# A change to a kernel

A Trainium2 kernel in raw Bass. Each change is traced through the code before it is run; then its result is given, and at the end why.

## The inputs

From the reference program:

~~~python
kernel_name = 'mk_perceiver_d1_seqx_r4_2daf17'
~~~

The reference program's inputs, by name, type and shape:

~~~text
x: float32 [64, 32, 256]
ctx_1024: float32 [64, 257, 256]
L0_xattn_Wq: float32 [256, 256]
L0_xattn_bq: float32 [256]
L0_xattn_Wk: float32 [256, 256]
L0_xattn_bk: float32 [256]
L0_xattn_Wv: float32 [256, 256]
L0_xattn_bv: float32 [256]
L0_xattn_Wr: float32 [256, 256]
L0_xattn_br: float32 [256]
L0_attn_W_q: float32 [32, 256]
L0_attn_W_k: float32 [32, 256]
L0_attn_gain: float32 [256]
L0_attn_bias: float32 [256]
L0_attn_log_mix: float32 []
L0_attn_log_scale: float32 []
L0_ffn_Wr: float32 [256, 8]
L0_ffn_W1: float32 [8, 256, 1024]
L0_ffn_b1: float32 [8, 1024]
L0_ffn_W2: float32 [8, 1024, 256]
L0_ffn_b2: float32 [8, 256]
~~~

## The kernel

This version passes the check below. Parts that the changes do not touch are left out, as marked.

~~~python
from contextlib import ExitStack
import numpy as np
import concourse.bass as bass
from concourse import mybir
F32 = mybir.dt.float32
BF16 = mybir.dt.bfloat16
I32 = mybir.dt.int32
ALU = mybir.AluOpType
ACT = mybir.ActivationFunctionType
AX = mybir.AxisListType
B, T, D, C = 64, 32, 256, 257
P = 128
DC = D // P
TOK = B * T
# ... lines 15 to 20 left out
H = 32
NBLK = TOK // P + E - 1
VALUES = 6
TOP = 8
EPS = 1e-5
INV_2PI = float(1.0 / (2.0 * np.pi))
TWO_PI = 6.283185
ROUND = float(3 << 22)
# ... lines 29 to 34 left out
def at_least(eng, sem, count):
    if not isinstance(count, int) or count > 0:
# ... lines 37 to 39 left out
def in_register(eng, count):
    return count if isinstance(count, int) else eng.to_reg(count)
def upto(value, most):
    return min(value, most) if isinstance(value, int) else value
def groups(k, parity, behind):
    g = 2 * k + parity - behind
    if isinstance(g, int) and not 0 <= g < NG:
        return None
    return g, (parity - behind) % 2, k + (parity - behind) // 2
# ... lines 49 to 65 left out
def perceiver_layer(nc, a, out):
    ctx = ExitStack()
    with ctx:
# ... lines 69 to 101 left out
        Wk, WkT, Wr = (room(DC * D).rearrange("p (c n) -> p c n", c=DC) for _ in range(3))
        Wkr = sb("Wkr", [P, DC, D])
# ... lines 104 to 106 left out
        bk = sb("bk", [P, DC])
        br = sb("br", [P, DC])
        bkr = sb("bkr", [P, DC])
        bv = sb("bv", [P, D])
        Wqk = sb("Wqk", [2 * H, D])
        WqkT = sb("WqkT", [P, DC, 2 * H])
# ... lines 113 to 117 left out
        logs = sb("logs", [P, 2])
        sc = sb("sc", [P, 12])
        b_parts = sb("b_parts", [P, F + D], BF16)
        last_rows = spare[0:B, D:2 * D]
        last_T, last_turns, last_frac = (spare[:, 2 * D + i * P:2 * D + (i + 1) * P].rearrange("p (c n) -> p c n", c=DC)
                                         for i in range(3))
        khat_last = sb("khat_last", [P, DC, B])
# ... lines 125 to 142 left out
        qB = sb("qB", [H, P])
        kB = sb("kB", [H, P])
# ... lines 145 to 202 left out
        b4, b5, b6, b7 = ps("b4"), ps("b5"), ps("b6"), ps("b7")
        p_score = b4[:, 0:C]
        p_pT = b4[:, 0:CF]
        p_attT = b4[:, 0:P]
        p_oT = b4[:, 0:D]
        p_xnT = b5[:, 0:D]
        p_sim = b5[:, 0:P]
        p_scoreB = b5[:, 0:P]
        p_msg = b5[:, 0:D]
        p_hT = b6[:, 0:D]
        p_qk = b6[0:2 * H, 0:P]
        p_q = b6[:, 0:D]
        p_a = b6[:, 0:D]
        p_o = b7[:, 0:D]
        p_xn3T = b7[:, 0:D]
# ... lines 218 to 224 stand in the diff
            st1_r mv1_r ve1_r rs1_r xn_r xb_r xnT_tr xnT_cp qproj q_r
            scoresA nmaxA_r probsA rsumA_r last_r pT_tr pT_cp pv o_r oT_tr oT_cp aproj x1_r
            st2_r mv2_r ve2_r rs2_r h_r hg_m hg_r hT_tr hT_cp sim_mm qk_mm qk_cp
            simm_r top_r marked_r pick_r base_r scoreB_mm selected nmaxB_r
            probsB rsumB_r att_r attT_tr attT_cp msg_mm ymsg_r y_r gelu_r x2_r
            st3_r mv3_r ve3_r rs3_r xn3_r xn3T_tr xn3T_cp route_mm logits_r
            route route_exp rank_mm in_blk_r in_lane_r in_values_r slot_mm token_r expert_r in_at_r x2_at_r out_at_r
            f_sel_r f_inT_tr f_inT_cp f_h_mm f_gelu f_hT_tr f_hT0_cp f_hT1_cp f_y_mm f_y_cp""".split()
        S = {n: sem(n) for n in names}
# ... lines 234 to 246 left out
        def col(v):
            return v.rearrange("(c p) -> p c", p=P)
        def rows(w):
            return w.rearrange("(c p) n -> p c n", p=P)
# ... lines 251 to 253 left out
        def _(pool):
            n = [0]
            def made(ins):
                n[0] += 1
                ins.then_inc(S["consts"], 1)
                pool.wait_ge(S["consts"], n[0])
            def keep(t, pattern, base, mult, cmp, fill):
                made(pool.affine_select(t, t, pattern, cmp, fill, base=base, channel_multiplier=mult))
            def rstd(g, mv, ve, rs, mv_r, ve_r, rs_r):
                count = in_register(pool, g + 1)
                settle(pool, S["consts"])
                pool.wait_ge(S[mv_r], count)
                pool.tensor_scalar(ve[:], mv[:, 1:2], EPS, None, ALU.add).then_inc(S[ve_r], 1)
                pool.wait_ge(S[ve_r], g + 1)
                pool.tensor_tensor(rs[:], ve[:], minus_half[:], ALU.pow).then_inc(S[rs_r], 1)
            def add_bv(g):
                pool.wait_ge(S["xn_r"], g + 1)
                pool.tensor_tensor(group_of(X, g), group_of(X, g), bv[:], ALU.add).then_inc(S["xb_r"], 1)
# ... lines 272 to 299 left out
            pool.wait_ge(S["w_ld"], 16 * W_LOADS)
            add_bv(0)
            def late_constants():
                pool.wait_ge(S["scal_dve"], 3)
                pool.tensor_scalar(gain_msg[:], gain, sc[:, 3:4], None, ALU.mult).then_inc(S["gains"], 1)
                pool.tensor_scalar(gain_self[:], gain, sc[:, 2:3], None, ALU.mult).then_inc(S["gains"], 1)
                for t, start, fill in ((causal, 0.0, LOWEST), (pickable, PICKED, 1.0), (unpicked, UNPICKED, OUTSIDE)):
                    v = t[:].rearrange("p (j n) -> p j n", j=BG)
                    made(pool.memset(t[:], start))
                    keep(v, [[-T, BG], [0, T]], 0, 1, ALU.is_ge, fill)
                    keep(v, [[T, BG], [0, T]], T - 1, -1, ALU.is_ge, fill)
                    if t is not unpicked:
                        keep(v, [[-T, BG], [-1, T]], 0, 1, ALU.is_gt, fill)
                made_at["masks"] = n[0]
# ... lines 314 to 327 stand in the diff
                    g, b, _ = two
                    count = in_register(pool, g - 1)
                    settle(pool, S["consts"])
                    at_least(pool, S["probsB"], count)
                    pool.tensor_copy(scoreB[:, b, :], unpicked[:]).then_inc(S["base_r"], 1)
                if coming:
                    rstd(coming[0], mv1, ve1, rs1, "mv1_r", "ve1_r", "rs1_r")
                if one:
                    g, b, q = one
                    counts = [in_register(pool, n) for n in (g + 1, 16 * BG * (q + 1))]
                    settle(pool, S["consts"])
# ... lines 339 to 341 left out
                    pool.tensor_scalar(o_norm[:], ctx_last[:, b, :], probs[:, CF:C], rsumA[:, 0:1], ALU.mult, ALU.mult
                                       ).then_inc(S["last_r"], 1)
                if four:
                    rstd(four[0], mv3, ve3, rs3, "mv3_r", "ve3_r", "rs3_r")
                if coming:
                    add_bv(coming[0])
                if two:
                    g, b, _ = two
                    pool.wait_ge(S["h_r"], g + 1)
                    at_least(pool, S["y_r"], g - 1)
# ... lines 352 to 358 stand in the diff
                gs = slice(half * NG // 2, (half + 1) * NG // 2)
                pool.wait_ge(S["in_blk_r"], half + 1)
                for i in (0, 1, 3, 4, 5):
                    pool.tensor_tensor(in_blk[:, gs, i, :], in_blk[:, gs, 2, :],
                                       values[:, gs, i:i + 1].to_broadcast([P, NG // 2, NBLK]), ALU.mult
                                       ).then_inc(S["in_values_r"], 1)
            def next_in(j, b):
                count = in_register(pool, j - 1)
                settle(pool, S["consts"])
# ... lines 368 to 370 left out
                settle(pool, S["consts"])
# ... lines 372 to 375 left out
            def next_x2(j, b):
                count = in_register(pool, j - 1)
                settle(pool, S["consts"])
# ... lines 379 to 381 left out
                settle(pool, S["consts"])
# ... lines 383 to 386 left out
            def store(j, b):
                count = in_register(pool, j + 1)
                settle(pool, S["consts"])
# ... lines 390 to 392 left out
                settle(pool, S["consts"])
# ... lines 394 to 397 left out
            def block_io(j, b, k):
                more = not isinstance(j, int)
# ... lines 400 to 418 left out
        def _(sp):
            def load_ctx(g, b):
                for i in range(CC):
                    sp.dma_start(ctx_rows[b][:, :, i, :],
                                 c_in[bass.ds(g * BG, BG), i * P:(i + 1) * P, :].rearrange("j p d -> p j d")
                                 ).then_inc(ctx_ld[b], 16)
            def load_last(g, b):
                for j in range(BG):
# ... lines 427 to 433 stand in the diff
            sp.wait_ge(S["w_ld"], 16 * W_LOADS)
            for g in range(2):
                load_last(g, g)
            sp.dma_start(X[:, 2:NG, :], x_v[:, 2:NG, :]).then_inc(S["xrest_ld"], 16)
            sp.wait_ge(S["consts"], made_at["bias_rows"])
            for i in range(3):
                at = slice(32 * i, 32 * i + E)
                sp.dma_start(bias_rows[at, 0:F], a["L0_ffn_b1"]).then_inc(S["bias_ld"], 16)
                sp.dma_start(bias_rows[at, F:F + D], a["L0_ffn_b2"]).then_inc(S["bias_ld"], 16)
            def load_w1(e):
                sp.dma_start(W1[:, bass.ds(e, 1)].rearrange("p e c f -> p (e c) f"),
                             a["L0_ffn_W1"][bass.ds(e, 1)].rearrange("e (c p) f -> p (e c) f", p=P)
                             ).then_inc(S["w1_ld"], 16)
            def keep(g, b):
                sp.wait_ge(S["xn3_r"], g + 1)
                sp.dma_start(xn3_dram[bass.ds(g * P, P), :], xn3[:, b, :]).then_inc(kept[b], 16)
                sp.dma_start(x2_dram[bass.ds(g * P, P), :], group_of(X, g)).then_inc(kept[b], 16)
            def next_group(g, b):
                sp.wait_ge(S["pv"], g - 1)
                load_ctx(g, b)
                sp.wait_ge(S["last_r"], g - 1)
                load_last(g, b)
                if not isinstance(g, int) or g >= 5:
# ... lines 457 to 461 left out
            with sp.Fori(PEELED // 2, NG // 2) as k:
# ... lines 463 to 468 left out
            sp.wait_ge(S["pv"], NG)
            sp.wait_ge(S["bias_split"], 6)
            for e in range(E):
                sp.dma_start(w2[:, e], rows(a["L0_ffn_W2"][e])).then_inc(S["w2_ld"], 16)
# ... lines 473 to 476 left out
        def _(v):
            def stats(g, st, st_r):
                v.bn_stats(st[:], group_of(X, g)).then_inc(S[st_r], 1)
            def moments(g, st, mv, st_r, mv_r):
                count = in_register(v, g + 1)
                settle(v, S["consts"])
                v.wait_ge(S[st_r], count)
                v.bn_aggr(mv[:], st[:]).then_inc(S[mv_r], 1)
            def normal(g, dst, mv, rs, rs_r, done):
                v.wait_ge(S[rs_r], g + 1)
                v.tensor_scalar(dst, group_of(X, g), mv[:, 0:1], rs[:, 0:1], ALU.subtract, ALU.mult
                                ).then_inc(S[done], 1)
            def stats_x(g):
                if isinstance(g, int) and g in (0, 2):
                    v.wait_ge(S["x_ld" if g == 0 else "xrest_ld"], 16)
                settle(v, S["consts"])
                at_least(v, S["rs1_r"], g)
                stats(g, st1, "st1_r")
            def normal_x(g, b):
                at_least(v, S["xnT_tr"], g - 1)
                normal(g, xn[:, b, :], mv1, rs1, "rs1_r", "xn_r")
            v.wait_ge(S["wkT_tr"], 1)
            v.tensor_copy(WkT.rearrange("p c n -> p (c n)"), pT[0][:]).then_inc(S["wkT_cp"], 1)
            stats_x(0)
            moments(0, st1, mv1, "st1_r", "mv1_r")
# ... lines 502 to 537 stand in the diff
                at_least(v, S["khat_r"], 4 * g + u - 1)
                v.tensor_scalar(frac[b], turns[b], ROUND, ROUND, ALU.add, ALU.subtract).then_inc(S["whole_r"], 1)
            def fraction(g, u):
                b = u % 2
                v.wait_ge(S["whole_r"], 4 * g + u + 1)
                v.tensor_tensor(frac[b], turns[b], frac[b], ALU.subtract).then_inc(S["frac_r"], 1)
            def ctx_T_copy(g, half):
                v.wait_ge(S["ctxT_tr"], 4 * g + 2 * half + 1)
                at_least(v, S["kproj"], 4 * g + 2 * half - 2)
                v.tensor_copy(ctx_T[:, 0, half * 512:(half + 1) * 512], pT[0][:]).then_inc(S["ctxT0_cp"], 1)
            def split_biases(third):
                def part(rows, n):
                    v.tensor_copy(b_parts[rows, :], bias_rows[rows, :]).then_inc(S["bias_split"], 1)
                    v.wait_ge(S["bias_split"], n)
                def rest(rows, n):
                    v.tensor_tensor(bias_rows[rows, :], bias_rows[rows, :], b_parts[rows, :], ALU.subtract
                                    ).then_inc(S["bias_split"], 1)
                    v.wait_ge(S["bias_split"], n)
                if third == 0:
                    v.wait_ge(S["bias_ld"], 6 * 16)
# ... lines 558 to 565 left out
            def step(k, parity):
                now, one, two, three, four, coming = (groups(k, parity, n) for n in (0, 1, 2, 3, 4, -1))
                if now:
                    ctx_T_copy(now[0], 0)
                if two:
                    g, b, _ = two
                    settle(v, S["consts"])
                    v.wait_ge(S["x1_r"], g + 1)
                    at_least(v, S["rs2_r"], g)
                    stats(g, st2, "st2_r")
                if now:
                    g, b, _ = now
# ... lines 578 to 583 stand in the diff
                    g, b, _ = four
                    v.wait_ge(S["ymsg_r"], g + 1)
                    v.wait_ge(S["hg_r"], g + 1)
                    at_least(v, S["gelu_r"], g)
                    v.tensor_tensor(y[:], y_msg[:], hg[:, b, :], ALU.add).then_inc(S["y_r"], 1)
                if one:
                    g, b, _ = one
                    v.wait_ge(S["scoresA"], g + 1)
                    v.tensor_reduce(nmaxA[:], p_score, AX.X, ALU.max, negate=True).then_inc(S["nmaxA_r"], 1)
# ... lines 593 to 597 left out
                if three:
                    g, b, _ = three
                    v.wait_ge(S["probsB"], g + 1)
                    v.reciprocal(rsumB[:], sumB[:]).then_inc(S["rsumB_r"], 1)
                if coming:
                    stats_x(coming[0])
                if three:
# ... lines 605 to 607 left out
                    v.tensor_scalar(att[:], expB[:], rsumB[:, 0:1], 0.0, ALU.mult, ALU.max).then_inc(S["att_r"], 1)
                if coming:
                    moments(coming[0], st1, mv1, "st1_r", "mv1_r")
                if one:
                    g, b, _ = one
                    v.wait_ge(S["probsA"], g + 1)
                    v.reciprocal(rsumA[:], sumA[:]).then_inc(S["rsumA_r"], 1)
                if coming:
                    normal_x(coming[0], coming[1])
                if isinstance(k, int) and 1 <= 2 * k + parity <= 3:
                    split_biases(2 * k + parity - 1)
                if four:
                    g, b, _ = four
                    v.wait_ge(S["gelu_r"], g + 1)
                    v.scalar_tensor_tensor(group_of(X, g), gel[:], sc[:, 9:10], group_of(X, g), ALU.mult, ALU.add
                                           ).then_inc(S["x2_r"], 1)
                    settle(v, S["consts"])
# ... lines 625 to 629 left out
                    v.wait_ge(S["pT_tr"], g + 1)
                    at_least(v, S["pv"], g)
                    v.tensor_copy(probsT[:].rearrange("p c n -> p (c n)"), p_pT).then_inc(S["pT_cp"], 1)
                if four:
                    moments(four[0], st3, mv3, "st3_r", "mv3_r")
                if two:
                    g, b, _ = two
                    if isinstance(g, int) and g == 0:
                        v.wait_ge(S["consts"], made_at["masks"])
# ... lines 639 to 644 stand in the diff
                    settle(v, S["consts"])
                    v.wait_ge(S["simm_r"], g + 1)
                    v.max(top8[:], simm[:]).then_inc(S["top_r"], 1)
                if now:
                    fraction(now[0], 0)
                if two:
                    g, b, _ = two
                    settle(v, S["consts"])
                    v.wait_ge(S["top_r"], g + 1)
# ... lines 654 to 668 left out
                if one:
# ... lines 670 to 672 left out
                    v.scalar_tensor_tensor(o_norm[:], p_o, rsumA[:, 0:1], o_norm[:], ALU.mult, ALU.add
                                           ).then_inc(S["o_r"], 1)
                if two:
                    g, b, _ = two
                    settle(v, S["consts"])
# ... lines 678 to 685 left out
                    normal(g, xn3[:, b, :], mv3, rs3, "rs3_r", "xn3_r")
                if two:
                    g, b, _ = two
                    v.wait_ge(S["selected"], g + 1)
                    v.tensor_reduce(nmaxB[:, b:b + 1], scoreB[:, b, :], AX.X, ALU.max, negate=True
                                    ).then_inc(S["nmaxB_r"], 1)
                if one:
                    g, b, _ = one
                    v.wait_ge(S["oT_tr"], g + 1)
# ... lines 695 to 704 stand in the diff
                    v.tensor_tensor(y_msg[:], p_msg, gain_msg[:], ALU.mult).then_inc(S["ymsg_r"], 1)
                if one:
                    g, b, _ = one
                    v.wait_ge(S["aproj"], g + 1)
                    v.wait_ge(S["xb_r"], g + 1)
                    v.tensor_tensor(group_of(X, g), p_a, group_of(X, g), ALU.add).then_inc(S["x1_r"], 1)
                if four:
                    g, b, _ = four
                    v.wait_ge(S["route_mm"], g + 1)
# ... lines 714 to 724 left out
            v.wait_ge(S["consts"], made_at["routing"])
            v.wait_ge(S["logits_r"], NG)
            then(v.tensor_reduce(per_token[:, 0, :], logits[:], AX.X, ALU.max))
            then(v.tensor_tensor(rt[0], logits[:], per_group(per_token[:, 0, :]), ALU.subtract))
# ... lines 729 to 732 left out
            then(v.tensor_tensor(rt[2], rt[0], per_expert(order_w[:]), ALU.mult))
            then(v.tensor_reduce(per_token[:, 0, :], rt[2], AX.X, ALU.max))
            then(v.tensor_tensor(onehot[:], rt[2], per_group(per_token[:, 0, :]), ALU.is_equal))
            then(v.tensor_reduce(starts[:], onehot[:].rearrange("p g e -> p e g"), AX.X, ALU.add))
            then(v.tensor_copy(cnt[:], starts[:]))
            made_at["onehot"] = n[0]
            then(v.tensor_reduce(per_token[:, 1, :], rt[1], AX.X, ALU.add))
            then(v.reciprocal(per_token[:, 0, :], per_token[:, 1, :]))
            then(v.tensor_tensor(p_max[:], per_token[:, 0, :], per_token[:, 2, :], ALU.mult))
            then(v.tensor_copy(values[:, :, 3], p_max[:]))
            then(v.tensor_tensor(p_rest, p_max[:], values[:, :, 3], ALU.subtract))
            then(v.tensor_copy(values[:, :, 4], p_rest))
            then(v.tensor_tensor(p_rest, p_rest, values[:, :, 4], ALU.subtract))
            then(v.tensor_copy(values[:, :, 5], p_rest))
            v.wait_ge(S["rank_mm"], 1)
            then(v.tensor_scalar(blocks_i[:, 0, :], b7[:, 0:E], float(P - 1), None, ALU.add))
            then(v.tensor_scalar(blocks_i[:, 1, :], blocks_i[:, 0, :], 7, None, ALU.logical_shift_right))
            then(v.tensor_copy(blocks[:], blocks_i[:, 1, :]))
            then(v.tensor_tensor_scan(ends[:], one8[:], blocks[:], 0.0, ALU.mult, ALU.add))
            then(v.tensor_tensor(starts[:], ends[:], blocks[:], ALU.subtract))
            then(v.tensor_scalar(starts[:], starts[:], float(P), None, ALU.mult))
            then(v.tensor_tensor(rt[0], b6[:, 0:NG * E].rearrange("p (g e) -> p g e", g=NG),
                                 per_expert(starts[:]), ALU.add))
            then(v.tensor_tensor(rt[2], rt[0], onehot[:], ALU.mult))
            then(v.tensor_reduce(per_token[:, 1, :], rt[2], AX.X, ALU.add))
# ... lines 758 to 760 left out
            then(v.scalar_tensor_tensor(slot_lane, slot_blk, float(-P), per_token[:, 1, :], ALU.mult, ALU.add))
# ... lines 762 to 776 left out
            then(v.tensor_reduce(expert[:], past, AX.X, ALU.add))
# ... lines 778 to 780 left out
            then(v.tensor_copy(by_slot.rearrange("p v n -> p (v n)"), b6[:, 0:VALUES * NBLK]))
            then(v.scalar_tensor_tensor(token[:, 0, :], by_slot[:, 0, :], float(P), by_slot[:, 1, :],
                                        ALU.mult, ALU.add))
            v.tensor_copy(token_i[:, 0, :], token[:, 0, :]).then_inc(S["token_r"], 1)
            then(v.tensor_scalar(token[:, 1, :], by_slot[:, 2, :], -1.0, 1.0, ALU.mult, ALU.add))
            then(v.scalar_tensor_tensor(token[:, 1, :], token[:, 1, :], pad_row[:, 0:1], token[:, 0, :],
                                        ALU.mult, ALU.add))
            v.tensor_copy(token_i[:, 1, :], token[:, 1, :]).then_inc(S["token_r"], 1)
            then(v.tensor_tensor(p_slot[:], by_slot[:, 3, :], by_slot[:, 4, :], ALU.add))
            then(v.tensor_tensor(p_slot[:], p_slot[:], by_slot[:, 5, :], ALU.add))
# ... lines 791 to 798 left out
            def expert_block(j, b, k):
# ... lines 800 to 802 left out
                if not isinstance(j, int) or j + 2 < NBLK:
# ... lines 804 to 807 left out
                v.scalar_tensor_tensor(f_out[:, b, :], p_out[b], p_slot[:, bass.ds(j, 1)], f_x2[:, b, :],
                                       ALU.mult, ALU.add).then_inc(S["f_y_cp"], 1)
                if not isinstance(j, int) or j + 2 < NBLK:
                    select(j + 2, b)
            v.wait_ge(S["expert_r"], 1)
            select(0, 0)
            select(1, 1)
            in_T(0, 0)
            in_T(1, 1)
# ... lines 817 to 824 stand in the diff
            act.dma_start(logs[:, 0:1], a["L0_attn_log_mix"].partition_broadcast(P)).then_inc(S["logs_ld"], 16)
            act.dma_start(logs[:, 1:2], a["L0_attn_log_scale"].partition_broadcast(P)).then_inc(S["logs_ld"], 16)
            act.dma_start(bq[:], col(a["L0_xattn_bq"]), allow_slow_non_contiguous=True).then_inc(S["w_ld"], 16)
            act.dma_start(Wq[:], rows(a["L0_xattn_Wq"])).then_inc(S["w_ld"], 16)
            act.dma_start(bv[:], a["L0_xattn_bv"].partition_broadcast(P)).then_inc(S["w_ld"], 16)
            act.dma_start(gain, a["L0_attn_gain"].partition_broadcast(P)).then_inc(S["w_ld"], 16)
# ... lines 831 to 845 stand in the diff
                act.copy(ctx_T[:, 1, half * 512:(half + 1) * 512], pT[1][:]).then_inc(S["ctxT1_cp"], 1)
            def turn(g, u):
                r = u % 2
                act.wait_ge(S["kproj"], 4 * g + u + 1)
                at_least(act, S["frac_r"], 4 * g + u - 1)
                act.activation(turns[r], pK[r][:], ACT.Identity, bias=bkr[:, r:r + 1]).then_inc(S["turns_r"], 1)
            def sine(g, b, u):
                half, r = u // 2, u % 2
                act.wait_ge(S["frac_r"], 4 * g + u + 1)
# ... lines 855 to 861 stand in the diff
                    ctx_T_copy(now[0], 0)
                if three:
                    g, b, _ = three
                    act.wait_ge(S["nmaxB_r"], g + 1)
                    at_least(act, S["att_r"], g)
                    act.activation(expB[:], scoreB[:, b, :], ACT.Exp, bias=nmaxB[:, b:b + 1], accum_out=sumB[:]
                                   ).then_inc(S["probsB"], 1)
                if one:
# ... lines 870 to 874 left out
                    act.activation(probs[:], p_score, ACT.Exp, bias=nmaxA[:, 0:1], accum_out=sumA[:]
# ... lines 876 to 880 left out
                    act.activation(gel[:], y[:], ACT.Gelu).then_inc(S["gelu_r"], 1)
                if four and now:
                    gelu_y()
                if two:
                    g, b, _ = two
                    act.wait_ge(S["hT_tr"], g + 1)
                    at_least(act, S["qk_mm"], g)
                    act.copy(hT[:].rearrange("p c n -> p (c n)"), p_hT).then_inc(S["hT_cp"], 1)
# ... lines 889 to 894 stand in the diff
                    g, b, _ = two
                    act.wait_ge(S["qk_mm"], g + 1)
                    at_least(act, S["scoreB_mm"], g)
                    act.mul(qB[:], p_qk[0:H, :], float(H ** -0.5)).then_inc(S["qk_cp"], 1)
                    act.copy(kB[:], p_qk[H:2 * H, :]).then_inc(S["qk_cp"], 1)
                if now:
                    g, b, _ = now
                    sine(g, b, 0)
                    ctx_T_copy(g, 1)
                    sine(g, b, 1)
                    if isinstance(g, int) and g == 0:
                        act.wait_ge(S["w_ld"], 16 * W_LOADS)
                    act.wait_ge(S["qproj"], g + 1)
                    at_least(act, S["scoresA"], g)
                    for c in range(DC):
                        act.activation(qT[:, c, :], p_q[:, c * P:(c + 1) * P], ACT.Identity, bias=bq[:, c:c + 1]
                                       ).then_inc(S["q_r"], 1)
                    turn(g, 2)
                    turn(g, 3)
                if four:
                    g, b, _ = four
                    act.wait_ge(S["xn3T_tr"], g + 1)
                    at_least(act, S["route_mm"], g)
                    act.copy(xn3T[:].rearrange("p c n -> p (c n)"), p_xn3T).then_inc(S["xn3T_cp"], 1)
                if now:
# ... lines 920 to 925 stand in the diff
            def gelus(j):
                at_least(act, S["f_hT_tr"], 2 * j)
                for i in range(2):
                    act.wait_ge(S["f_h_mm"], 2 * j + i + 1)
                    act.activation(f_h[:, i * 512:(i + 1) * 512], pK[i][:], ACT.Gelu).then_inc(S["f_gelu"], 1)
            def expert_block(j, b, k):
                act.wait_ge(S["f_hT_tr"], 2 * j + 2)
                at_least(act, S["f_y_mm"], j)
                act.copy(f_hT[:, 512:1024], pT[1][:]).then_inc(S["f_hT1_cp"], 1)
                if not isinstance(j, int) or j + 1 < NBLK:
                    gelus(j + 1)
            gelus(0)
            run_blocks(act, expert_block)
        @block.tensor
        def _(pe):
            def transposed(dst, src, done=None):
                k = src.shape[0]
                ins = pe.transpose(dst, src, ident[0:k, 0:k])
# ... lines 944 to 983 stand in the diff
                    at_least(pe, S["ctxT0_cp" if c == 0 else "ctxT1_cp"], 2 * g + half)
                    for i in range(4):
                        src = ctx_rows[b][:, 2 * half + i // 2, i % 2, c * P:(c + 1) * P]
                        transposed(pT[c][:, i * P:(i + 1) * P], src, "ctxT_tr" if i == 3 else None)
            def ctx_project(g, half, r):
                pe.wait_ge(S["ctxT0_cp"], 2 * g + half + 1)
                pe.wait_ge(S["ctxT1_cp"], 2 * g + half + 1)
                at_least(pe, S["turns_r"], 4 * g + 2 * half + r - 1)
                for c in range(DC):
                    mm = pe.matmul(pK[r][:], Wkr[:, c, r * P:(r + 1) * P],
                                   ctx_T[:, c, half * 512:(half + 1) * 512], start=c == 0, stop=c == DC - 1)
                mm.then_inc(S["kproj"], 1)
            def step(k, parity):
                now, one, two, three, four = (groups(k, parity, n) for n in (0, 1, 2, 3, 4))
# ... lines 998 to 1006 left out
                if one:
                    g, b, _ = one
                    pe.wait_ge(S["khat_r"], 4 * g + 4)
                    pe.wait_ge(S["klast_r"], g + 1)
                    pe.wait_ge(S["q_r"], 2 * g + 2)
                    at_least(pe, S["oT_cp"], g)
                    at_least(pe, S["attT_cp"], g - 2)
                    for r in range(DC):
                        for j in range(BG):
                            mm = pe.matmul(p_score[j * T:(j + 1) * T, :], qT[:, r, j * T:(j + 1) * T],
# ... lines 1017 to 1024 stand in the diff
                    pe.wait_ge(S["x1_r"], g + 1)
                    for c in range(DC):
                        transposed(p_hT[:, c * P:(c + 1) * P], h[:, b, c * P:(c + 1) * P],
# ... lines 1028 to 1033 stand in the diff
                    for c in range(CC):
                        transposed(p_pT[:, c * P:(c + 1) * P], probs[:, c * P:(c + 1) * P],
                                   "pT_tr" if c == CC - 1 else None)
# ... lines 1037 to 1042 stand in the diff
                        mm = pe.matmul(p_sim, hT[:, c, :], hT[:, c, :], start=c == 0, stop=c == DC - 1)
                    mm.then_inc(S["sim_mm"], 1)
                    for c in range(DC):
                        mm = pe.matmul(p_qk, WqkT[:, c, :], hT[:, c, :], start=c == 0, stop=c == DC - 1)
                    mm.then_inc(S["qk_mm"], 1)
# ... lines 1048 to 1053 stand in the diff
                    at_least(pe, S["o_r"], g)
                    at_least(pe, S["logits_r"], g - 3)
                    for c in range(CC):
                        for j in range(BG):
                            mm = pe.matmul(p_o[j * T:(j + 1) * T, :], probsT[:, c, j * T:(j + 1) * T],
                                           ctx_rows[b][:, j, c, :], start=c == 0, stop=c == CC - 1,
                                           skip_group_check=True)
                    mm.then_inc(S["pv"], 1)
                if three:
# ... lines 1063 to 1072 left out
                if now:
                    g, b, _ = now
                    if isinstance(g, int) and g == 0:
                        pe.wait_ge(S["w_ld"], 16 * W_LOADS)
# ... lines 1077 to 1079 left out
                    for r in range(DC):
                        for c in range(DC):
                            mm = pe.matmul(p_q[:, r * P:(r + 1) * P], Wq[:, c, r * P:(r + 1) * P], xnT[:, c, :],
                                           start=c == 0, stop=c == DC - 1)
                    mm.then_inc(S["qproj"], 1)
# ... lines 1085 to 1107 left out
                if one:
# ... lines 1109 to 1112 left out
                    for c in range(DC):
                        mm = pe.matmul(p_a, o_T[:, c, :], Wv[:, c, :], start=c == 0, stop=c == DC - 1)
                    mm.then_inc(S["aproj"], 1)
                if four:
                    g, b, _ = four
                    pe.wait_ge(S["xn3T_cp"], g + 1)
                    for c in range(DC):
                        mm = pe.matmul(p_route, xn3T[:, c, :], Wroute[:, c, :], start=c == 0, stop=c == DC - 1)
                    mm.then_inc(S["route_mm"], 1)
            run_steps(pe, step)
            pe.wait_ge(S["route"], made_at["onehot"])
            pe.matmul(b6[:, 0:NG * E], tri[:], onehot[:].rearrange("p g e -> p (g e)"), start=True, stop=False,
                      skip_group_check=True)
            for g in range(NG - 1):
                later = NG - 1 - g
                pe.matmul(b6[:, (g + 1) * E:NG * E], ones[:],
                          onehot[:, g:g + 1, :].to_broadcast([P, later, E]), start=False, stop=g == NG - 2,
                          skip_group_check=True)
            pe.matmul(b7[:, 0:E], ones[:], cnt[:], start=True, stop=True).then_inc(S["rank_mm"], 1)
            for g in range(NG):
# ... lines 1133 to 1135 left out
                mm = pe.matmul(b6[:, 0:VALUES * NBLK], in_lane[:, g, :],
                               in_blk[:, g].rearrange("p v n -> p (v n)"), start=g == 0, stop=g == NG - 1)
            mm.then_inc(S["slot_mm"], 1)
            def in_T(j, b, k):
                pe.wait_ge(f_in_ld[b], 16 * (k + 1))
                if isinstance(j, int) and j == 0:
# ... lines 1142 to 1148 left out
            def up(j, b, e):
                pe.wait_ge(S["f_inT_cp"], j + 1)
                pe.wait_ge(S["f_sel_r"], j + 1)
                for i in range(2):
                    at_least(pe, S["f_gelu"], 2 * (j - 1) + i + 1)
                    pe.matmul(pK[i][:], f_sel[:, b, :], b_parts[:, i * 512:(i + 1) * 512], start=True, stop=False)
                    for c in range(DC):
                        mm = pe.matmul(pK[i][:], f_inT[:, b, c * P:(c + 1) * P],
                                       W1[:, bass.ds(e, 1), c, i * 512:(i + 1) * 512].rearrange("p o n -> p (o n)"),
                                       start=False, stop=c == DC - 1)
                    mm.then_inc(S["f_h_mm"], 1)
            def expert_block(j, b, k):
                more = not isinstance(j, int)
# ... lines 1162 to 1177 left out
                if not more and j == 0:
                    pe.wait_ge(S["w2_ld"], 16 * E)
# ... lines 1180 to 1182 left out
                for c in range(FC):
                    mm = pe.matmul(acc, f_hT[:, c * P:(c + 1) * P],
                                   w2[:, bass.ds(e, 1), c, :].rearrange("p o n -> p (o n)"),
                                   start=False, stop=c == FC - 1)
                mm.then_inc(S["f_y_mm"], 1)
            in_T(0, 0, 0)
            in_T(1, 1, 0)
            pe.wait_ge(S["w1_ld"], 16 * E)
# ... lines 1191 to 1193 left out
_INS = ["x", "ctx_1024", "L0_xattn_Wq", "L0_xattn_bq", "L0_xattn_Wk", "L0_xattn_bk", "L0_xattn_Wv", "L0_xattn_bv",
        "L0_xattn_Wr", "L0_xattn_br", "L0_attn_W_q", "L0_attn_W_k", "L0_attn_gain", "L0_attn_bias",
        "L0_attn_log_mix", "L0_attn_log_scale", "L0_ffn_Wr", "L0_ffn_W1", "L0_ffn_b1", "L0_ffn_W2", "L0_ffn_b2"]
def kernel(**inputs):
# ... lines 1198 to 1209 left out
    o = nc.dram_tensor("out_0_dram", (B, T, D), F32, kind="ExternalOutput").ap()
# ... lines 1211 to 1213 left out
~~~

## The check

Each version is built for the chip and then run in the instruction-level simulator with its race detector on. The run must end, and the outputs must be finite and agree with the reference within bounds. A version can fail by a data race, a semaphore race, a deadlock, NaN or inf, wrong values, a read of memory that it has not written, or a refusal by the build. The simulator fills memory that was never written with NaN and refuses most reads of bytes that still belong to an earlier tile.

## Change 1, to the kernel above

~~~diff
--- before.py
+++ after.py
@@ -218,7 +218,7 @@
         p_route = b7[:, 0:E]
         p_in = (b6[:, 0:D], b7[:, 0:D])
         p_out = (b4[:, 0:D], b5[:, 0:D])
-        names = """consts wk_ld wqk_ld w_ld x_ld xrest_ld last_ld bias_ld logs_ld w1_ld w2_ld
+        names = """consts wk_ld wr_ld bk_ld wqk_ld w_ld x_ld xrest_ld last_ld bias_ld logs_ld w1_ld w2_ld
             wkT_tr wkT_cp wkr_mm wkr_cp wqkT_tr wqkT_cp bkr_mm bkr_sum bkr_cp lastT_tr lastT_cp lastK_mm
             last_turn last_whole last_fr khat_last_r scal_act scal_dve gains bias_split
             ctxT_tr ctxT0_cp ctxT1_cp kproj turns_r whole_r frac_r khat_r klast_r
@@ -314,14 +314,15 @@
                 pool.wait_ge(S["gains"], 2)
             def step(k, parity):
                 now, one, two, three, four, coming = (groups(k, parity, n) for n in (0, 1, 2, 3, 4, -1))
-                if now:
+                first = isinstance(k, int) and 2 * k + parity == 0
+                def last_key():
                     g, b, _ = now
-                    if isinstance(g, int) and g == 0:
-                        pool.wait_ge(S["khat_last_r"], 1)
                     settle(pool, S["consts"])
                     at_least(pool, S["scoresA"], g - 1)
                     pool.tensor_copy(khat[b][:, :, :, CF], khat_last[:, :, bass.ds(g * BG, BG)]
                                      ).then_inc(S["klast_r"], 1)
+                if now and not first:
+                    last_key()
                 if two:
                     rstd(two[0], mv2, ve2, rs2, "mv2_r", "ve2_r", "rs2_r")
                 if two:
@@ -352,7 +353,9 @@
                     pool.tensor_tensor(hg[:, b, :], h[:, b, :], gain_self[:], ALU.mult).then_inc(S["hg_m"], 1)
                     pool.wait_ge(S["hg_m"], g + 1)
                     pool.tensor_tensor(hg[:, b, :], hg[:, b, :], gbias[:], ALU.add).then_inc(S["hg_r"], 1)
-                if isinstance(k, int) and 2 * k + parity == 0:
+                if first:
+                    pool.wait_ge(S["khat_last_r"], 1)
+                    last_key()
                     late_constants()
             run_steps(pool, step)
             for half in range(2):
@@ -427,7 +430,7 @@
                     sp.dma_start(ctx_last[j * T:(j + 1) * T, b, :],
                                  c_in[bass.ds(g * BG + j, 1), CF, :].to_broadcast([T, D])).then_inc(last_row_ld[b], 16)
             sp.dma_start(Wk, rows(a["L0_xattn_Wk"])).then_inc(S["wk_ld"], 16)
-            sp.dma_start(Wr, rows(a["L0_xattn_Wr"])).then_inc(S["wk_ld"], 16)
+            sp.dma_start(Wr, rows(a["L0_xattn_Wr"])).then_inc(S["wr_ld"], 16)
             load_ctx(0, 0)
             sp.dma_start(last_rows, c_in[:, CF, :]).then_inc(S["last_ld"], 16)
             load_ctx(1, 1)
@@ -502,36 +505,41 @@
             v.wait_ge(S["wkr_mm"], 1)
             v.tensor_scalar(Wkr[:].rearrange("p c n -> p (c n)"), pK[0][:], INV_2PI, None, ALU.mult
                             ).then_inc(S["wkr_cp"], 1)
-            v.wait_ge(S["bkr_mm"], 1)
-            v.tensor_tensor(bkr[:], b4[:, 0:DC], br[:], ALU.add).then_inc(S["bkr_sum"], 1)
-            v.wait_ge(S["bkr_sum"], 1)
-            v.tensor_scalar(bkr[:], bkr[:], INV_2PI, 0.25, ALU.mult, ALU.add).then_inc(S["bkr_cp"], 1)
-            v.wait_ge(S["wqkT_tr"], 1)
-            v.tensor_copy(WqkT[:].rearrange("p c n -> p (c n)"), b5[:, 0:DC * 2 * H]).then_inc(S["wqkT_cp"], 1)
-            v.wait_ge(S["lastT_tr"], 1)
-            v.tensor_copy(last_T.rearrange("p c n -> p (c n)"), b7[:, 0:DC * B]).then_inc(S["lastT_cp"], 1)
             normal_x(0, 0)
-            v.wait_ge(S["lastK_mm"], 1)
-            v.wait_ge(S["bkr_cp"], 1)
-            for r in range(DC):
-                v.tensor_scalar(last_turns[:, r, :], b6[:, r * B:(r + 1) * B], bkr[:, r:r + 1], None, ALU.add
-                                ).then_inc(S["last_turn"], 1)
-            v.wait_ge(S["last_turn"], 2)
-            v.tensor_scalar(last_frac, last_turns, ROUND, ROUND, ALU.add, ALU.subtract
-                            ).then_inc(S["last_whole"], 1)
-            v.wait_ge(S["last_whole"], 1)
-            v.tensor_tensor(last_frac, last_turns, last_frac, ALU.subtract).then_inc(S["last_fr"], 1)
-            v.wait_ge(S["scal_act"], 1)
-            v.tensor_scalar(sc[:, 1:2], sc[:, 0:1], 1.0, None, ALU.add).then_inc(S["scal_dve"], 1)
-            v.wait_ge(S["scal_dve"], 1)
-            v.reciprocal(sc[:, 2:3], sc[:, 1:2]).then_inc(S["scal_dve"], 1)
-            v.wait_ge(S["scal_dve"], 2)
-            v.tensor_scalar(sc[:, 3:4], sc[:, 2:3], -1.0, 1.0, ALU.mult, ALU.add).then_inc(S["scal_dve"], 1)
-            v.tensor_scalar(sc[:, 8:9], logs[:, 1:2], 0.0, 0.01, ALU.max, ALU.add).then_inc(S["scal_dve"], 1)
-            v.wait_ge(S["scal_act"], 4)
-            v.wait_ge(S["scal_dve"], 4)
-            v.tensor_tensor(sc[:, 9:10], sc[:, 7:8], sc[:, 8:9], ALU.add).then_inc(S["scal_dve"], 1)
-            v.wait_ge(S["scal_dve"], 5)
+            def key_bias():
+                v.wait_ge(S["bkr_mm"], 1)
+                v.wait_ge(S["bk_ld"], 2 * 16)
+                v.tensor_tensor(bkr[:], b4[:, 0:DC], br[:], ALU.add).then_inc(S["bkr_sum"], 1)
+                v.wait_ge(S["bkr_sum"], 1)
+                v.tensor_scalar(bkr[:], bkr[:], INV_2PI, 0.25, ALU.mult, ALU.add).then_inc(S["bkr_cp"], 1)
+            def early_copies():
+                v.wait_ge(S["wqkT_tr"], 1)
+                v.wait_ge(S["lastT_tr"], 1)
+                v.tensor_copy(WqkT[:].rearrange("p c n -> p (c n)"), b7[:, 0:DC * 2 * H]).then_inc(S["wqkT_cp"], 1)
+                v.tensor_copy(last_T.rearrange("p c n -> p (c n)"), b7[:, P:P + DC * B]).then_inc(S["lastT_cp"], 1)
+            def last_keys():
+                v.wait_ge(S["lastK_mm"], 1)
+                v.wait_ge(S["bkr_cp"], 1)
+                for r in range(DC):
+                    v.tensor_scalar(last_turns[:, r, :], b4[:, P + r * B:P + (r + 1) * B], bkr[:, r:r + 1], None, ALU.add
+                                    ).then_inc(S["last_turn"], 1)
+                v.wait_ge(S["last_turn"], 2)
+                v.tensor_scalar(last_frac, last_turns, ROUND, ROUND, ALU.add, ALU.subtract
+                                ).then_inc(S["last_whole"], 1)
+                v.wait_ge(S["last_whole"], 1)
+                v.tensor_tensor(last_frac, last_turns, last_frac, ALU.subtract).then_inc(S["last_fr"], 1)
+            def scalars():
+                v.wait_ge(S["scal_act"], 1)
+                v.tensor_scalar(sc[:, 1:2], sc[:, 0:1], 1.0, None, ALU.add).then_inc(S["scal_dve"], 1)
+                v.wait_ge(S["scal_dve"], 1)
+                v.reciprocal(sc[:, 2:3], sc[:, 1:2]).then_inc(S["scal_dve"], 1)
+                v.wait_ge(S["scal_dve"], 2)
+                v.tensor_scalar(sc[:, 3:4], sc[:, 2:3], -1.0, 1.0, ALU.mult, ALU.add).then_inc(S["scal_dve"], 1)
+                v.tensor_scalar(sc[:, 8:9], logs[:, 1:2], 0.0, 0.01, ALU.max, ALU.add).then_inc(S["scal_dve"], 1)
+                v.wait_ge(S["scal_act"], 4)
+                v.wait_ge(S["scal_dve"], 4)
+                v.tensor_tensor(sc[:, 9:10], sc[:, 7:8], sc[:, 8:9], ALU.add).then_inc(S["scal_dve"], 1)
+                v.wait_ge(S["scal_dve"], 5)
             def whole(g, u):
                 b = u % 2
                 v.wait_ge(S["turns_r"], 4 * g + u + 1)
@@ -578,6 +586,8 @@
                     v.wait_ge(S["xnT_tr"], g + 1)
                     at_least(v, S["qproj"], g)
                     v.tensor_copy(xnT[:].rearrange("p c n -> p (c n)"), p_xnT).then_inc(S["xnT_cp"], 1)
+                    if isinstance(g, int) and g == 0:
+                        key_bias()
                 if two:
                     moments(two[0], st2, mv2, "st2_r", "mv2_r")
                 if four:
@@ -639,6 +649,8 @@
                     v.wait_ge(S["sim_mm"], g + 1)
                     v.tensor_tensor(simm[:], p_sim, causal[:], ALU.add).then_inc(S["simm_r"], 1)
                 if now:
+                    if isinstance(now[0], int) and now[0] == 0:
+                        early_copies()
                     whole(now[0], 0)
                 if two:
                     g, b, _ = two
@@ -695,10 +707,14 @@
                     at_least(v, S["aproj"], g)
                     v.tensor_copy(o_T[:].rearrange("p c n -> p (c n)"), p_oT).then_inc(S["oT_cp"], 1)
                 if now:
+                    if isinstance(now[0], int) and now[0] == 0:
+                        last_keys()
                     whole(now[0], 2)
                     fraction(now[0], 2)
                     whole(now[0], 3)
                     fraction(now[0], 3)
+                    if isinstance(now[0], int) and now[0] == 0:
+                        scalars()
                 if three:
                     g, b, _ = three
                     v.wait_ge(S["msg_mm"], g + 1)
@@ -817,8 +833,8 @@
             run_blocks(v, expert_block)
         @block.scalar
         def _(act):
-            act.dma_start(bk[:], col(a["L0_xattn_bk"]), allow_slow_non_contiguous=True).then_inc(S["wk_ld"], 16)
-            act.dma_start(br[:], col(a["L0_xattn_br"]), allow_slow_non_contiguous=True).then_inc(S["wk_ld"], 16)
+            act.dma_start(bk[:], col(a["L0_xattn_bk"]), allow_slow_non_contiguous=True).then_inc(S["bk_ld"], 16)
+            act.dma_start(br[:], col(a["L0_xattn_br"]), allow_slow_non_contiguous=True).then_inc(S["bk_ld"], 16)
             act.dma_start(X[:, 0:2, :], x_v[:, 0:2, :]).then_inc(S["x_ld"], 16)
             act.dma_start(Wqk[0:H, :], a["L0_attn_W_q"]).then_inc(S["wqk_ld"], 16)
             act.dma_start(Wqk[H:2 * H, :], a["L0_attn_W_k"]).then_inc(S["wqk_ld"], 16)
@@ -831,15 +847,16 @@
             act.dma_start(gbias[:], a["L0_attn_bias"].partition_broadcast(P)).then_inc(S["w_ld"], 16)
             act.dma_start(Wv[:], rows(a["L0_xattn_Wv"])).then_inc(S["w_ld"], 16)
             act.dma_start(Wroute[:], rows(a["L0_ffn_Wr"])).then_inc(S["w_ld"], 16)
-            act.wait_ge(S["logs_ld"], 2 * 16)
-            act.activation(sc[:, 0:1], logs[:, 0:1], ACT.Exp, scale=-1.0).then_inc(S["scal_act"], 1)
-            act.activation(sc[:, 5:6], logs[:, 1:2], ACT.Abs).then_inc(S["scal_act"], 1)
-            act.wait_ge(S["scal_act"], 2)
-            act.activation(sc[:, 6:7], sc[:, 5:6], ACT.Exp, scale=-1.0).then_inc(S["scal_act"], 1)
-            act.wait_ge(S["scal_act"], 3)
-            act.activation(sc[:, 7:8], sc[:, 6:7], ACT.Ln, bias=1.0).then_inc(S["scal_act"], 1)
-            act.wait_ge(S["last_fr"], 1)
-            act.activation(khat_last[:], last_frac, ACT.Sin, scale=TWO_PI).then_inc(S["khat_last_r"], 1)
+            def late_constants():
+                act.wait_ge(S["last_fr"], 1)
+                act.activation(khat_last[:], last_frac, ACT.Sin, scale=TWO_PI).then_inc(S["khat_last_r"], 1)
+                act.wait_ge(S["logs_ld"], 2 * 16)
+                act.activation(sc[:, 0:1], logs[:, 0:1], ACT.Exp, scale=-1.0).then_inc(S["scal_act"], 1)
+                act.activation(sc[:, 5:6], logs[:, 1:2], ACT.Abs).then_inc(S["scal_act"], 1)
+                act.wait_ge(S["scal_act"], 2)
+                act.activation(sc[:, 6:7], sc[:, 5:6], ACT.Exp, scale=-1.0).then_inc(S["scal_act"], 1)
+                act.wait_ge(S["scal_act"], 3)
+                act.activation(sc[:, 7:8], sc[:, 6:7], ACT.Ln, bias=1.0).then_inc(S["scal_act"], 1)
             def ctx_T_copy(g, half):
                 act.wait_ge(S["ctxT_tr"], 4 * g + 2 * half + 2)
                 at_least(act, S["kproj"], 4 * g + 2 * half - 2)
@@ -855,7 +872,6 @@
                 at_least(act, S["scoresA"], g - 1)
                 act.activation(khat[b][:, r, 2 * half:2 * half + 2, 0:CF], frac[r].rearrange("p (j n) -> p j n", j=2),
                                ACT.Sin, scale=TWO_PI).then_inc(S["khat_r"], 1)
-            act.wait_ge(S["bkr_cp"], 1)
             def step(k, parity):
                 now, one, two, three, four = (groups(k, parity, n) for n in (0, 1, 2, 3, 4))
                 if now:
@@ -889,6 +905,8 @@
                 if four and not now:
                     gelu_y()
                 if now:
+                    if isinstance(now[0], int) and now[0] == 0:
+                        act.wait_ge(S["bkr_cp"], 1)
                     turn(now[0], 0)
                     turn(now[0], 1)
                 if two:
@@ -920,6 +938,8 @@
                     g, b, _ = now
                     sine(g, b, 2)
                     sine(g, b, 3)
+                    if isinstance(g, int) and g == 0:
+                        late_constants()
             run_steps(act, step)
             act.wait_ge(S["route"], made_at["route_sub"])
             act.activation(rt[1], rt[0], ACT.Exp).then_inc(S["route_exp"], 1)
@@ -944,40 +964,42 @@
                 if done:
                     ins.then_inc(S[done], 1)
             pe.wait_ge(S["consts"], made_at["ident"])
-            pe.wait_ge(S["wk_ld"], 64)
+            pe.wait_ge(S["wk_ld"], 16)
             for ec in range(DC):
                 for dc in range(DC):
                     transposed(pT[0][:, (ec * DC + dc) * P:(ec * DC + dc + 1) * P], Wk[:, dc, ec * P:(ec + 1) * P],
                                "wkT_tr" if (ec, dc) == (DC - 1, DC - 1) else None)
             pe.wait_ge(S["wkT_cp"], 1)
+            pe.wait_ge(S["wr_ld"], 16)
             for dc in range(DC):
                 for ec in range(DC):
                     mm = pe.matmul(pK[0][:, dc * D:(dc + 1) * D], WkT[:, ec, dc * P:(dc + 1) * P], Wr[:, ec, :],
                                    start=ec == 0, stop=ec == DC - 1)
             mm.then_inc(S["wkr_mm"], 1)
-            for r in range(DC):
-                for ec in range(DC):
-                    mm = pe.matmul(b4[:, r:r + 1], Wr[:, ec, r * P:(r + 1) * P], bk[:, ec:ec + 1],
-                                   start=ec == 0, stop=ec == DC - 1)
-            mm.then_inc(S["bkr_mm"], 1)
-            pe.wait_ge(S["wqk_ld"], 32)
-            for c in range(DC):
-                transposed(b5[:, c * 2 * H:(c + 1) * 2 * H], Wqk[:, c * P:(c + 1) * P],
-                           "wqkT_tr" if c == DC - 1 else None)
-            pe.wait_ge(S["last_ld"], 16)
-            for c in range(DC):
-                transposed(b7[:, c * B:(c + 1) * B], last_rows[:, c * P:(c + 1) * P],
-                           "lastT_tr" if c == DC - 1 else None)
-            pe.wait_ge(S["wkr_cp"], 1)
-            pe.wait_ge(S["lastT_cp"], 1)
-            for r in range(DC):
+            def key_bias():
+                pe.wait_ge(S["bk_ld"], 2 * 16)
+                for r in range(DC):
+                    for ec in range(DC):
+                        mm = pe.matmul(b4[:, r:r + 1], Wr[:, ec, r * P:(r + 1) * P], bk[:, ec:ec + 1],
+                                       start=ec == 0, stop=ec == DC - 1)
+                mm.then_inc(S["bkr_mm"], 1)
+            def early_transposes():
+                pe.wait_ge(S["wqk_ld"], 32)
                 for c in range(DC):
-                    mm = pe.matmul(b6[:, r * B:(r + 1) * B], Wkr[:, c, r * P:(r + 1) * P], last_T[:, c, :],
-                                   start=c == 0, stop=c == DC - 1)
-            mm.then_inc(S["lastK_mm"], 1)
-            pe.wait_ge(S["bkr_cp"], 1)
-            pe.wait_ge(S["wqkT_cp"], 1)
-            pe.wait_ge(S["last_turn"], 2)
+                    transposed(b7[:, c * 2 * H:(c + 1) * 2 * H], Wqk[:, c * P:(c + 1) * P],
+                               "wqkT_tr" if c == DC - 1 else None)
+                pe.wait_ge(S["last_ld"], 16)
+                for c in range(DC):
+                    transposed(b7[:, P + c * B:P + (c + 1) * B], last_rows[:, c * P:(c + 1) * P],
+                               "lastT_tr" if c == DC - 1 else None)
+            def last_keys():
+                pe.wait_ge(S["lastT_cp"], 1)
+                pe.wait_ge(S["bkr_sum"], 1)
+                for r in range(DC):
+                    for c in range(DC):
+                        mm = pe.matmul(b4[:, P + r * B:P + (r + 1) * B], Wkr[:, c, r * P:(r + 1) * P], last_T[:, c, :],
+                                       start=c == 0, stop=c == DC - 1)
+                mm.then_inc(S["lastK_mm"], 1)
             def ctx_transposes(g, b, q, half):
                 pe.wait_ge(ctx_ld[b], 16 * CTX_LOADS * (q + 1))
                 for c in range(DC):
@@ -1017,8 +1039,13 @@
                                            khat[b][:, r, j, :], start=r == 0, stop=r == DC - 1,
                                            skip_group_check=True)
                     mm.then_inc(S["scoresA"], 1)
+                first = isinstance(k, int) and 2 * k + parity == 0
+                if first:
+                    pe.wait_ge(S["wkr_cp"], 1)
                 if now:
                     ctx_project(now[0], 0, 0)
+                if first:
+                    key_bias()
                 if two:
                     g, b, _ = two
                     pe.wait_ge(S["h_r"], g + 1)
@@ -1028,6 +1055,8 @@
                                    "hT_tr" if c == DC - 1 else None)
                 if now:
                     ctx_project(now[0], 0, 1)
+                if first:
+                    early_transposes()
                 if one:
                     g, b, _ = one
                     pe.wait_ge(S["probsA"], g + 1)
@@ -1037,6 +1066,8 @@
                 if two:
                     g, b, _ = two
                     pe.wait_ge(S["hT_cp"], g + 1)
+                    if isinstance(g, int) and g == 0:
+                        pe.wait_ge(S["wqkT_cp"], 1)
                     at_least(pe, S["xnT_cp"], upto(g + 3, NG))
                     at_least(pe, S["ymsg_r"], g - 1)
                     for c in range(DC):
@@ -1048,6 +1079,8 @@
                 if now:
                     g, b, q = now
                     ctx_transposes(g, b, q, 1)
+                if first:
+                    last_keys()
                 if one:
                     g, b, _ = one
                     pe.wait_ge(S["pT_cp"], g + 1)
~~~

### Trace

1. The hunks in order.
- Names: adds `wr_ld`, `bk_ld`.
- Pool step: the `khat[b][..., CF]` copy becomes `last_key()`; for g = 0 it moves to the end of step 0, behind `khat_last_r`.
- SP: `Wr` signals `wr_ld`.
- DVE: the prologue is cut into `key_bias`, `early_copies` (b7), `last_keys` (b4) and `scalars`, all called in step 0.
- ACT: `bk`, `br` signal `bk_ld`; `late_constants` goes to the end of step 0 with Sin first; the `bkr_cp` wait moves before `turn(0, 0)`.
- PE: `wk_ld` 16, `wr_ld` 16; `key_bias` (b4[:, 0:2]), `early_transposes` (b7[:, 0:128], b7[:, 128:256]), `last_keys` (b4[:, 128:256]) move into step 0. The prologue waits on `bkr_cp`, `wqkT_cp` and `last_turn` 2 are removed; `wqkT_cp` returns before `p_qk`, `wkr_cp` before the first `ctx_project`.

2. DMA counts. `wk_ld` has one DMA, waited at 16; `wr_ld` one, 16; `bk_ld` two, waited at 32 on PE and DVE. Every wait is the full count. `Wr` in PE `key_bias` sits behind the PE's own `wr_ld` wait.

3. Is there a cycle in step 0 (now = 0, coming = 1, the rest None)? PE order: `wkr_cp`, project(0,0,0), `key_bias`, project(0,0,1), `early_transposes`, ctx_transposes half 1, `last_keys`, qproj, then the half-1 projections.
- DVE `key_bias` needs `bkr_mm`, which needs project(0,0,0), which needs `ctxT0_cp` 1 from DVE `ctx_T_copy(0, 0)`, earlier on DVE, and `ctxT1_cp` 1 from ACT, which no longer stands behind `bkr_cp`.
- ACT: `bkr_cp`, then `turn(0,0)` (`kproj` 1) and `turn(0,1)` (`kproj` 2); both are reachable.
- DVE `early_copies` needs both transposes, which need only DMAs. It precedes `whole(0, 0)`, so `lastT_cp` arrives without ACT.
- PE `last_keys` needs `lastT_cp` and `bkr_sum`, both earlier on DVE than anything waiting for PE half 1.
- DVE `last_keys` needs `lastK_mm`, issued before the half-1 projections. `whole(0,3)` needs `khat_r` 2, from `sine(0,0,1)`; `fraction(0,3)` releases `sine(0,0,3)`.
- ACT `late_constants` needs `last_fr` (earlier), DVE `scalars` needs `scal_act` 1 and 4, which follow.
- Pool has finished `rstd(1)` and `add_bv(1)` before it waits for `khat_last_r`, then `scal_dve` 3. `normal_x(1)` precedes `scalars` on DVE.
No printed wait closes a loop.

4. Bank b4 inside step 0. PE writes columns 0:2, increments `bkr_mm`; DVE waits on it and reads, incrementing `bkr_sum`. PE `last_keys` has `pe.wait_ge(S["bkr_sum"], 1)` before writing columns 128:256. Its groups run r = 0 then r = 1, each closed before the next `start`, and the Trainium skill, PSUM — Partial Sum Buffer, states that a first matmul clears bits and leaves data. DVE reads after `lastK_mm` 1. Ordered so far.

5. The removed `pe.wait_ge(S["last_turn"], 2)`: what now orders the DVE reads of b4[:, 128:256] before the step-1 score matmul into `p_score = b4[:, 0:C]`? That block (one = 0) waits `khat_r` 4, `klast_r` 1, `q_r` 2. `klast_r` 1 comes from Pool `last_key`, after `khat_last_r` 1, from the ACT Sin after `last_fr` 1, from DVE after `last_whole` 1 after `v.wait_ge(S["last_turn"], 2)`. Each link is a wait on a completion increment. The line `pe.wait_ge(S["klast_r"], g + 1)` closes it. `p_attT` is first used at step 3.

6. Bank b7. Both transpose sets finish before the two copies, since DVE waits on `wqkT_tr` and `lastT_tr` first; no PE write overlaps a read. The next PE write is `p_o = b7[:, 0:D]` in step 1. Is the `WqkT` copy complete, now that `wqkT_cp` is waited only at step 2? The pv block waits `pT_cp` 1, a DVE increment issued after `v.wait_ge(S["last_turn"], 2)`, `last_whole` and `scal_dve` waits. For `last_T`, PE itself waited `lastT_cp` 1. For `WqkT` there is no direct wait; both `lastT_cp` and `pT_cp` come from later instructions on the same DVE queue, which that PSUM page describes as strict FIFO. The copy is a read of b7 by an earlier instruction of the engine whose later completions PE waits on, with many DVE instructions between. This is the thinnest edge; nothing printed shows an overlap.

7. Banks b5 and b6. The prologue no longer touches them, so `p_xnT` and `p_q` in step 0 lose nothing with the removed `wqkT_cp` and `last_turn` waits. pT[0]: `wkT_cp` 1 still precedes ctx_transposes. pK[0]: DVE reads it until `wkr_cp`, and PE waits on that before project(0,0,0), which also covers the read of `Wkr` there and in `last_keys`.

8. `bkr`. Written by DVE up to `bkr_cp`; ACT waits on it before its first `turn`, DVE `last_keys` waits too. `WqkT` is read by `p_qk` behind `wqkT_cp` 1 at two = 0.

9. Pool `last_key`. The closure reads `now` of the same step, g = 0, b = 0; `at_least(scoresA, -1)` is skipped. `klast_r` counts stay in order: 1 at the end of step 0, 2 at step 1 into `khat[1]`, g + 1 after; the last trip g = 15 waits `scoresA` 14 as before. Column CF is disjoint from the ACT writes to 0:CF. `first` is False for a register k. Later reads of `khat_last` follow the Pool's wait in step 0.

10. `sc` and `logs`. DVE reads `logs[:, 1:2]` after `scal_act` 1, which follows `logs_ld` 32. `scal_act` reaches 4, `scal_dve` 5. `sc[:, 9:10]` is first read at four = 0, step 4, behind `scal_dve` 5. Pool reads `sc[:, 2:4]` behind `scal_dve` 3; the third increment is `sc[:, 3:4]`, issued ahead of the fourth on the same queue.

11. Aliasing through longer lifetimes. `Wr` (from `room`) is now read by PE in step 0, and `last_rows`, `last_T`, `last_turns`, `last_frac` (in `spare`) live until the end of ACT step 0. `gain` may share `spare` but is loaded by a DMA unchanged in place. What else shares `room` and `spare` is defined in lines left out. Printed candidates with new timing: `split_biases` starts at step 1, its DMAs wait on a `consts` count; `h`, `hg`, `probs` start at step 1 or later behind `scoresA`, which step 5 places after the ACT Sin. No printed line writes these names during step 0.

12. Legality. All new operands are DVE reads of one PSUM input, PE writes inside one bank (columns up to 256 of 512), no Pool access to PSUM. Two semaphores are added; no space grows.

13. Weighing. No cycle was found, every count matches, and each removed wait has a replacement. The riskiest new access is the step-1 score matmul over b4 against the DVE `last_keys` reads, closed by `pe.wait_ge(S["klast_r"], g + 1)`; next is the `p_o` write over the `WqkT` source, covered by `lastT_cp` and `pT_cp` on the same queue. A data race through that edge or through unseen sharing of `room` and `spare` remains possible, not shown. The version is expected to pass.

Verdict before the run: it passes the check (chance of passing: 66 in 100).

### Result

The version passed the check.

## Why change 1 passed

A near version failed with a data race:

~~~text
PsumBankConflict: PSUM bank conflict (core 0): DVE READ(b7) and the earlier PE WRITE(b7) both use PSUM bank 7, partitions 0-31, and nothing orders them: the earlier instruction is PE instruction #30 and engine DVE is only synchronized with PE instructions through #28.
Prior Instruction I-3784 :  PE Matmult out=[dt.float32@b7_set+192:[[512, 128], [1, 64]]] in=[dt.float32@ident_set:[[128, 64], [1, 64]], dt.float32@XF_set+3456:[[4096, 64], [1, 128]]] start_tensor_calc=True stop_tensor_calc=True is_transpose=True tile_size=(64, 128) tile_position=(0, 0)  update:S[lastT_tr]++1
[cut]
~~~

From that version to this one:

~~~diff
--- before.py
+++ after.py
@@ -515,6 +515,6 @@
             def early_copies():
                 v.wait_ge(S["wqkT_tr"], 1)
+                v.wait_ge(S["lastT_tr"], 1)
                 v.tensor_copy(WqkT[:].rearrange("p c n -> p (c n)"), b7[:, 0:DC * 2 * H]).then_inc(S["wqkT_cp"], 1)
-                v.wait_ge(S["lastT_tr"], 1)
                 v.tensor_copy(last_T.rearrange("p c n -> p (c n)"), b7[:, P:P + DC * B]).then_inc(S["lastT_cp"], 1)
             def last_keys():
~~~

The change moves both early transposes into one PSUM bank: the `Wqk` set to `b7[:, 0:128]` and the `last_rows` set to `b7[:, 128:256]`. In the passing kernel they stood in b5 and b7, so a wait on `wqkT_tr` alone was enough for the `WqkT` copy.

The deciding rule is in the Trainium skill, PSUM — Partial Sum Buffer: two engines in the same bank and quadrant collide even on disjoint columns, so the guard goes by bank. The message applies the same rule.

The near version issued the `WqkT` copy behind `wqkT_tr` only. The message names the earlier access: the PE transpose at `b7_set+192`, 64 columns wide, with `update:S[lastT_tr]++1`. That is c = 1 of `P + c * B`, 128 + 64 = 192. DVE was synchronized through PE #28 and the write is #30, a gap of two that matches the two `last_rows` transposes. The DVE instruction is cut from the message; the diff identifies it as the `WqkT` copy, the one printed DVE read of b7 that stood ahead of the `lastT_tr` wait.

This version puts `v.wait_ge(S["lastT_tr"], 1)` before both copies, so both transpose sets are complete before DVE reads b7. In b4, `pe.wait_ge(S["bkr_sum"], 1)` and `pe.wait_ge(S["klast_r"], g + 1)` do the same work; no version without them is shown.

On a chip. No chip run of this version is shown, and a pass in the simulator leaves that open.

The trace in hindsight. Step 6 decided it: both transpose sets end before either copy, because DVE waits on `wqkT_tr` and `lastT_tr` first. One line of step 3 is false as written: `lastT_cp` does not arrive without ACT, because PE issues `early_transposes` behind `ctx_project(0, 0, 0)`, which waits on `ctxT1_cp` 1 from ACT. That copy stands ahead of ACT's `bkr_cp` wait, so the finding of no cycle holds. The step gave this one line without the bank rule, and step 13 ranked the b4 score matmul and the `p_o` write as riskier. The run settles, for the checker only, the `p_o` edge of step 6 and the sharing of `room` and `spare` in step 11. Step 11 rested on left-out lines, step 3 on the left-out PE waits before qproj and the place of the half-1 projections, step 7 on the left-out place of the `p_xnT` transposes.

To carry over. When a change packs two PE outputs into disjoint columns of one PSUM bank, check that the first read by another engine waits for the last PE write to that bank and quadrant, not only for the columns it reads, or that the later PE write waits for that read, as `last_keys` does in b4 through `bkr_sum`.
